# A change to a kernel

A Trainium2 kernel in raw Bass. Each change is traced through the code before it is run; then its result is given, and at the end why.

## The inputs

From the reference program:

~~~python
kernel_name = 'mk_hybrid_d2_jaxref_r8_c7c349'
~~~

The reference program's inputs, by name, type and shape:

~~~text
L0_attn_a_x: float32 [2, 1024, 256]
L0_attn_a_lora_start_indices: int32 [4]
L0_attn_a_Wq: float32 [256, 256]
L0_attn_a_Aq: float32 [4, 16, 256]
L0_attn_a_Bq: float32 [4, 256, 16]
L0_attn_a_Wk: float32 [256, 256]
L0_attn_a_Ak: float32 [4, 16, 256]
L0_attn_a_Bk: float32 [4, 256, 16]
L0_attn_a_Wv: float32 [256, 256]
L0_attn_a_Av: float32 [4, 16, 256]
L0_attn_a_Bv: float32 [4, 256, 16]
L0_attn_a_Wo: float32 [256, 256]
L0_attn_a_Ao: float32 [4, 16, 256]
L0_attn_a_Bo: float32 [4, 256, 16]
L0_attn_b_Wq: float32 [256, 256]
L0_attn_b_Wk: float32 [256, 256]
L0_attn_b_Wv: float32 [256, 256]
L0_attn_b_Wf: float32 [32, 256]
L0_attn_b_bf: float32 [32]
L0_attn_b_Wo: float32 [256, 256]
L0_ffn_lut: float32 [16]
L0_ffn_gate_idx: int32 [688, 256]
L0_ffn_up_idx: int32 [688, 256]
L0_ffn_down_idx: int32 [256, 688]
L1_attn_a_W_qkv: float32 [256, 768]
L1_attn_a_b_qkv: float32 [768]
L1_attn_a_W_out: float32 [256, 256]
L1_attn_a_b_out: float32 [256]
L1_attn_b_gamma: float32 [256]
L1_attn_b_beta: float32 [256]
L1_attn_b_W_in: float32 [256, 384]
L1_attn_b_b_in: float32 [384]
L1_attn_b_W_out: float32 [128, 256]
L1_attn_b_b_out: float32 [256]
L1_attn_b_W_skip: float32 [256, 256]
L1_attn_b_b_skip: float32 [256]
L1_ffn_W_fc: float32 [1024, 256]
L1_ffn_W_proj: float32 [256, 1024]
~~~

## The kernel

This version passes the check below. Parts that the changes do not touch are left out, as marked.

~~~python
from contextlib import ExitStack
import numpy as np
import concourse.bass as bass
from concourse import mybir
F32 = mybir.dt.float32
F32R = mybir.dt.float32r
BF16 = mybir.dt.bfloat16
I32 = mybir.dt.int32
ACT = mybir.ActivationFunctionType
ALU = mybir.AluOpType
AX = mybir.AxisListType.X
P = 128
BATCH, SEQ, DIM = 2, 1024, 256
TILES = SEQ // P
KD = DIM // P
CHUNK = 512
CHUNKS = SEQ // CHUNK
# ... lines 18 to 21 left out
INTER = 688
IT = -(-INTER // P)
# ... lines 24 to 27 left out
SCAN = 128
GH = 4
SLOTS = 4
PAIRS = [(0, 0), (0, 1), (0, 2), (1, 0), (1, 1), (2, 0)]
NP = len(PAIRS)
RUNS = [(0, 3), (3, 2), (5, 1)]
WHOLE, HALF_ROWS = 128, 64
# ... lines 35 to 40 stand in the diff
class Phase:
    def __init__(self, nc, old):
        self.nc, self.old, self.ctx, self.mine = nc, old, ExitStack(), []
    def sem(self, name):
        s = self.ctx.enter_context(self.nc.semaphore(name))
        self.mine.append(s)
        return s
# ... lines 48 to 60 left out
def build(nc, io, out, upto=99):
    old = []
    with ExitStack() as ctx:
        def sb(name, shape, dt=F32):
            return ctx.enter_context(nc.sbuf_tensor(name, shape, dt))
# ... lines 66 to 74 left out
        xnT = sb("xnT", [P, KD, SEQ])
# ... lines 76 to 97 left out
        wout = sb("wout", [P, DIM])
        wskip = sb("wskip", [P, KD, DIM])
        bin_ = sb("bin", [P, 3])
        gb = sb("gb", [P, 2, KD])
        bos = sb("bos", [P, 2, DIM])
        cs = sb("cs", [P, 2, SEQ])
# ... lines 104 to 110 stand in the diff
        adapter = sb("adapter", [LR, 1])
        starts = sb("starts", [LR, N_LORA], I32)
        lutb = sb("lutb", [P, LUT])
        ps = ctx.enter_context(nc.psum_tensor("ps", [P, 8, CHUNK], F32))
        with ExitStack() as part:
            psb_ = lambda name, shape, dt=F32: part.enter_context(nc.sbuf_tensor(name, shape, dt))
            arena_q, arena_k, probs = psb_("arena_q", [P, 8192]), psb_("arena_k", [P, 8192]), psb_("probs", [P, 4, 2, CHUNK])
        with ExitStack() as part:
            psb_ = lambda name, shape, dt=F32R: part.enter_context(nc.sbuf_tensor(name, shape, dt))
# ... lines 120 to 125 left out
        with ExitStack() as part:
            psb_ = lambda name, shape, dt=F32R: part.enter_context(nc.sbuf_tensor(name, shape, dt))
# ... lines 128 to 131 left out
        with ExitStack() as part:
            psb_ = lambda name, shape, dt=F32R: part.enter_context(nc.sbuf_tensor(name, shape, dt))
            x_hi, x_lo = psb_("x_hi", [P, KD, SEQ]), psb_("x_lo", [P, KD, SEQ])
            h_hi, h_lo = psb_("h_hi", [P, HT, SEQ]), psb_("h_lo", [P, HT, SEQ])
        with ExitStack() as part:
            psb_ = lambda name, shape, dt=F32: part.enter_context(nc.sbuf_tensor(name, shape, dt))
# ... lines 138 to 141 left out
        def psb(bank, rows, cols):
            return ps[0:rows, bank, :].bitcast(BF16)[:, 0:cols]
# ... lines 144 to 146 left out
        def lora(ph, name, room, banks):
            lora_ld, base_ld, masked, delta_ready, w_ready, chain = (
                ph.sem(f"{name}_{s}") for s in ("lora_ld", "base_ld", "masked", "delta_ready", "w_ready", "chain"))
            la, lb = (room[0:LR, i * 4 * DIM:(i + 1) * 4 * DIM].rearrange("p (a n) -> p a n", a=4) for i in range(2))
            def sp(sp):
                sp.dma_start(la, io["loraA"].rearrange("(a r) n -> r a n", r=LR)).then_inc(lora_ld, 16)
                sp.dma_start(lb, io["loraB"].rearrange("(a r) n -> r a n", r=LR)).then_inc(lora_ld, 16)
                sp.dma_start(wA[:].rearrange("p a k n -> p (a k) n"),
                             io["wA"].rearrange("(m p) n -> p m n", p=P)).then_inc(base_ld, 16)
            def dve_mask(dve):
                n_chain = [0]
                def settle(ins):
                    n_chain[0] += 1
                    ins.then_inc(chain, 1)
                    dve.wait_ge(chain, n_chain[0])
# ... lines 162 to 168 left out
            def pe(pe):
                pe.wait_ge(masked, 1)
                for a in range(4):
                    for k in range(KD):
                        mm = pe.matmul(ps[:, banks[a], k * DIM:(k + 1) * DIM], la[:, a, k * P:(k + 1) * P], lb[:, a, :],
                                       start=True, stop=True)
                    mm.then_inc(delta_ready, 1)
# ... lines 176 to 184 left out
        def prologue():
            with Phase(nc, old) as ph:
                ld_small, ld_idx, ld_fc, idx_clear, id_ready = [ph.sem(n) for n in ("ld_small", "ld_idx", "ld_fc", "idx_clear", "id_ready")]
                lut_parts, diag_ready, hit_ready, decoding, kept_hi, kept_lo, lo_stored = [
                    ph.sem(n) for n in ("lut_parts", "diag_ready", "hit_ready", "decoding", "kept_hi", "kept_lo", "lo_stored")]
                absd, tern, signs, tr_ready, tr_free = [ph.sem(n) for n in ("absd", "tern", "signs", "tr_ready", "tr_free")]
                block = ph.block()
                lo = lora(ph, "lora0", v_aug[:].rearrange("p t n -> p (t n)"), (0, 1, 2, 3))
                pos = attn_tok[:].rearrange("p a b -> p (a b)")
                neg = xnT[:].rearrange("p a b -> p (a b)")
                NG = 2048 // GROUP
                TERN_STEPS = 7
                def scales(m):
                    sc = u_sb[:, m, 0:256]
# ... lines 199 to 205 stand in the diff
                    ph.clear_old(sp)
                    sp.wait_ge(idx_clear, 1)
                    sp.dma_start(lutb[:], io["lut"].partition_broadcast(P)).then_inc(ld_idx, 16)
                    sp.dma_start(idf[:], io["id_f"]).then_inc(ld_idx, 16)
                    sp.dma_start(gate_up(idx), io["gu_idx"].rearrange("(k p) n -> p k n", p=P)).then_inc(ld_idx, 16)
                    di = down(idx)
                    sp.dma_start(di[:, 0:IT - 1, :], io["down_idx"][0:(IT - 1) * P, :].rearrange("(i p) n -> p i n", p=P)).then_inc(ld_idx, 16)
                    sp.dma_start(di[0:INTER - (IT - 1) * P, IT - 1, :], io["down_idx"][(IT - 1) * P:INTER, :]).then_inc(ld_idx, 16)
                    sp.dma_start(wraw[:, 0, :].rearrange("p (t n) -> p t n", t=HT),
                                 io["fc"].rearrange("(t p) n -> p t n", p=P)).then_inc(ld_fc, 16)
                    sp.dma_start(wraw[:, 1, :].rearrange("p (t n) -> p t n", t=KD),
                                 io["proj"].rearrange("(t p) n -> p t n", p=P)).then_inc(ld_fc, 16)
                    small = [(wB[:].rearrange("p a k n -> p (a k) n"), io["wB"].rearrange("(m p) n -> p m n", p=P)),
                             (wC[:].rearrange("p a k n -> p (a k) n"), io["wC"].rearrange("(m p) n -> p m n", p=P)),
                             (wf[:], io["wf"].rearrange("(k p) n -> p k n", p=P)),
                             (bf[:], io["bf"]),
                             (bqk[:].rearrange("p a b -> p (a b)"), io["bqk"]),
                             (bv[:], io["bv"].partition_broadcast(P)),
                             (bo[:], io["bo"].partition_broadcast(P)),
                             (win[:], io["win"].rearrange("(k p) n -> p k n", p=P)),
                             (wout[:], io["wout"]),
                             (wskip[:], io["wskip"].rearrange("(k p) n -> p k n", p=P)),
                             (bin_[:], io["bin"]),
                             (gb[:].rearrange("p a b -> p (a b)"), io["gb"]),
                             (bos[:, 0, :], io["bout"].partition_broadcast(P)),
# ... lines 231 to 236 stand in the diff
                             (masks_half[:].rearrange("p a r n -> p (a r n)").bitcast(F32), io["masks_half"])]
                    assert len(small) == N_SMALL
                    for dst, src in small:
                        sp.dma_start(dst, src).then_inc(ld_small, 16)
                    lo.sp(sp)
                    for r, (c0, n) in enumerate(rounds):
# ... lines 243 to 247 left out
                def _(pool):
# ... lines 249 to 251 left out
                    bc = lambda a: a.unsqueeze(2).to_broadcast([P, NG, GROUP])
# ... lines 253 to 263 left out
                def _(dve):
                    n_tern = [0]
                    def ternary(m, i):
# ... lines 267 to 281 left out
                        else:
# ... lines 283 to 286 left out
                            ins = dve.tensor_tensor(three(dst), three(wb[:, m, :]), bound.unsqueeze(2).to_broadcast([P, NG, GROUP]), op)
# ... lines 288 to 291 left out
                    steps = [(m, i) for m in range(2) for i in range(TERN_STEPS)]
# ... lines 293 to 299 left out
                    for r, (c0, n) in enumerate(rounds):
                        for v in range(LUT):
# ... lines 302 to 307 left out
                            if q % 2 == 1 and q > 14 and steps:
                                ternary(*steps.pop(0))
                    keep_lo(len(rounds) - 1)
                    for st in steps:
                        ternary(*st)
                    dve.wait_ge(idx_clear, 2)
                    dve.wait_ge(ld_small, 16 * N_SMALL)
# ... lines 315 to 317 left out
                def _(act):
# ... lines 319 to 321 left out
                    def diagonals(q):
                        if q >= 4:
                            act.wait_ge(decoding, q - 3)
                        for part, lut in enumerate((lut_hi, lut_lo)):
                            a = act.activation(diag[:, q % 4, part, :], idf[:], ACT.Copy, scale=lut[:, q % LUT:q % LUT + 1].bitcast(F32))
# ... lines 327 to 348 left out
                    for r in range(len(rounds)):
                        for v in range(LUT):
# ... lines 351 to 353 left out
                            if r == 0 and v >= 4 and v % 3 == 1:
                                m, step = (v - 4) // 6, (v - 4) // 3 % 2
                                if step == 0:
# ... lines 357 to 366 left out
                def _(pe):
                    for r, (c0, n) in enumerate(rounds):
                        for v in range(LUT):
# ... lines 370 to 375 left out
                            for part in range(2):
                                for b in range(3):
                                    m = min(CHUNK, n - b * CHUNK)
                                    mm = pe.matmul(ps[:, 3 * part + b, 0:m], diag[:, q % 4, part, :], hits[:, q % 3, b * CHUNK:b * CHUNK + m],
                                                   start=(v == 0), stop=(v == LUT - 1))
                            mm.then_inc(decoding, 1)
# ... lines 382 to 401 left out
        def row_tiles(ph, name, kind, w=None, bias=(), norms=1, split=None, before=None, row=None, hidden=None):
            LATE = 2 if norms == 2 else 3
            sem = lambda s: ph.sem(f"{name}_{s}")
            x_in = [sem(f"x_in{t}") for t in range(TILES)] if kind == "load" else None
            turned_in, attnT_ready, po_ready, x_new = sem("turned_in"), sem("attnT_ready"), sem("po_ready"), sem("x_new")
            chain, pt_ready, kept, rest_kept, biased, stored = (
                sem(s) for s in ("chain", "pt_ready", "kept", "rest_kept", "biased", "stored"))
            var_ready, sd_ready, n_ready = ([sem(f"{s}{j}") for j in range(2)] for s in ("var_ready", "sd_ready", "n_ready"))
# ... lines 410 to 414 left out
            def sp(sp):
                if kind == "load":
                    xi = io["x"][bass.ds(row, 1), :, :].rearrange("o (t p) n -> p (o t) n", p=P)
# ... lines 418 to 433 left out
            def pe(pe, next_job=lambda pe, i: None, late=None):
# ... lines 435 to 440 left out
                def project(t):
# ... lines 442 to 449 left out
                    elif kind == "lut":
                        rows = [min(P, INTER - i * P) for i in range(IT)]
                        parts = [(h[0:r, i, tok], down(wp)[0:r, i, :]) for i, r in enumerate(rows)
# ... lines 453 to 455 left out
                    else:
                        parts = [(yT[:, tok], wout[:])] + [(xnT[:, k, tok], wskip[:, k, :]) for k in range(KD)]
                    for i, (lhsT, rhs) in enumerate(parts):
                        mm = pe.matmul(po, lhsT, rhs, start=(i == 0), stop=(i == len(parts) - 1))
                    mm.then_inc(po_ready, 1)
# ... lines 461 to 482 left out
            def dve(dve, next_job=lambda dve, i: None, late=None):
                n_chain = [0]
                def settle(ins):
                    n_chain[0] += 1
                    ins.then_inc(chain, 1)
                    dve.wait_ge(chain, n_chain[0])
# ... lines 489 to 539 left out
            def act(act, next_job=lambda act, i: None, late=None):
# ... lines 541 to 549 left out
                def keep_out(t):
# ... lines 551 to 554 left out
                    if norms == 2:
                        for k in range(KD):
                            a = act.activation(uT[:, k, tok], ps[:, 4 + t % 2, (2 + k) * P:(3 + k) * P], ACT.Identity,
                                               scale=gb[:, 0, k:k + 1], bias=gb[:, 1, k:k + 1])
# ... lines 559 to 578 left out
        def lut_hidden(ph, name, before):
            wlo_loaded, gu_ready, silu_ready, h_ready, hi_ready, lo_ready = (
                ph.sem(f"{name}_{s}") for s in ("wlo_loaded", "gu_ready", "silu_ready", "h_ready", "hi_ready", "lo_ready"))
            jobs = [(i, c) for c in range(CHUNKS) for i in range(IT)]
            bank = lambda n: (6, 0, 2)[n % 3]
# ... lines 584 to 591 left out
            def pe_job(pe, n):
# ... lines 593 to 605 left out
                for g in range(2):
                    for at, (k, wp, xp) in enumerate(parts):
                        mm = pe.matmul(ps[0:r, bank(n) + g, :], gate_up(wp)[:, k, g * INTER + i * P:g * INTER + i * P + r],
                                       xp[:, k, tok], start=(at == 0), stop=(at == len(parts) - 1))
                mm.then_inc(gu_ready, 1)
            def act_job(act, n):
                if n < len(jobs):
# ... lines 613 to 617 left out
                    act.activation(h_ring[0:r, n % 4, :], ps[0:r, bank(n), :], ACT.Silu).then_inc(silu_ready, 1)
# ... lines 619 to 639 left out
        def tern_hidden(ph, name, before):
            f_ready, relu_ready, h_ready, hi_ready, lo_ready, sq_ready, added, summed, ms_ready, root_ready, scale_ready = (
                ph.sem(f"{name}_{s}") for s in ("f_ready", "relu_ready", "h_ready", "hi_ready", "lo_ready", "sq_ready", "added",
                                                "summed", "ms_ready", "root_ready", "scale_ready"))
            jobs = [(m, c) for c in range(CHUNKS) for m in range(HT)]
            bank = lambda n: (2, 3, 6)[n % 3]
# ... lines 646 to 657 left out
            def pe_job(pe, n):
                if n < len(jobs):
# ... lines 660 to 667 left out
                    for i, (k, xp) in enumerate(parts):
                        mm = pe.matmul(ps[:, bank(n), :], w1T[:, k, m * P:(m + 1) * P], xp[:, k, c * CHUNK:(c + 1) * CHUNK],
                                       start=(i == 0), stop=(i == len(parts) - 1))
                    mm.then_inc(f_ready, 1)
                for c in range(CHUNKS):
                    if n == HT * (c + 1) + LAG - 1:
# ... lines 674 to 676 left out
                        for t in range(per):
                            mm = pe.matmul(ps[:, SUMS, c * per + t:c * per + t + 1], total[:, t * P:(t + 1) * P], onesf[:, 0:1],
                                           start=True, stop=True)
                        mm.then_inc(summed, 1)
            def act_job(act, n):
                if n < len(jobs):
# ... lines 683 to 686 left out
                    act.activation(r_ring[:, n % 2, :], ps[:, bank(n), :], ACT.Relu).then_inc(relu_ready, 1)
# ... lines 688 to 700 left out
            def dve_job(dve, n):
                if n < len(jobs):
# ... lines 703 to 705 left out
                    dve.scalar_tensor_tensor(out=h_ring[:, n % 4, :], in0=ps[:, bank(n), :], scalar=0.0, in1=r_ring[:, n % 2, :],
# ... lines 707 to 714 left out
                for c in range(CHUNKS):
                    if n == HT * (c + 1) + LAG - 1:
                        of = slice(c * per, (c + 1) * per)
                        dve.wait_ge(summed, c + 1)
                        dve.tensor_scalar(rms[:, 0, of], ps[:, SUMS, of], 1.0 / HIDDEN, float(np.finfo(np.float32).eps),
# ... lines 720 to 722 left out
            def pool(pool):
                for n, (m, c) in enumerate(jobs):
                    if m == 0:
                        continue
# ... lines 727 to 737 left out
        def scan(ph, before):
            g_ready, gate_done, one_minus, ab_ready, h_ready, y_ready = (
                ph.sem(f"scan_{s}") for s in ("g_ready", "gate_done", "one_minus", "ab_ready", "h_ready", "y_ready"))
# ... lines 741 to 745 left out
            def pe_job(pe, n):
# ... lines 747 to 753 left out
                for k in range(KD):
                    mm = pe.matmul(ps[:, banks[c][e], :], win[:, k, e * SCAN:(e + 1) * SCAN],
                                   uT[:, k, c * CHUNK:(c + 1) * CHUNK], start=(k == 0), stop=(k == KD - 1))
                mm.then_inc(g_ready, 1)
# ... lines 758 to 784 left out
        def plan(rows):
            per_tile = GH * rows // P
            PASS1 = []
            for half in range(2):
                for t in range(4 * half, TILES):
                    n = min(P * (t + 1) - CHUNK * half, CHUNK)
                    per = min(CHUNK // n, per_tile)
                    for slot in range(0, per_tile, per):
                        for side in range(P // rows):
                            PASS1.append((half, n, side, slot, per, t, t // 4 == half))
            PASS2 = [(c, j) for c in range(CHUNKS) for j in range(4 * (c + 1))]
            AHEAD, TURN_LAG = 0.17, 3
            width = [(c + 1) * CHUNK - max(c * CHUNK, j * P) for c, j in PASS2]
            ends = [(sum(width[:k]) + width[k] * (i + 1) / 4) / sum(width) for k in range(len(PASS2)) for i in range(4)]
            DEAL = [[[] for _ in range(4)] for _ in PASS2]
            EARLY = 0
# ... lines 801 to 806 left out
            last = max(i for i in range(4 * len(PASS2)) if (1, len(PASS1) - 1) in DEAL[i // 4][i % 4])
            TURN_MAX = last + TURN_LAG
# ... lines 809 to 811 left out
            for n in range(1, len(JOBS) + 1):
                ORDER += [("qk", n)] if n < len(JOBS) else []
                ORDER += [("rot", n - 1)]
# ... lines 815 to 829 left out
            pl = Plan()
            pl.rows, pl.per_tile, pl.masks = rows, per_tile, masks_whole if rows == WHOLE else masks_half
            pl.PASS1, pl.PASS2, pl.DEAL, pl.EARLY, pl.TURN_MAX = PASS1, PASS2, DEAL, EARLY, TURN_MAX
            pl.JOBS, pl.FIRST, pl.ORDER, pl.START, pl.p1_bank, pl.p1_before = JOBS, FIRST, ORDER, START, p1_bank, p1_before
            pl.pairs = [(0, 1), (2, 3)] if rows == WHOLE else [(0, 2), (1, 3)]
            return pl
        def attention(ph, name, d, w, before, ffn, scale=1.0, q_scale=None, rope=False, bias=False, gates=False, rows=WHOLE):
            pl = plan(rows)
            sides, per_tile, masks = P // rows, pl.per_tile, pl.masks
            PASS1, PASS2, DEAL, EARLY, TURN_MAX = pl.PASS1, pl.PASS2, pl.DEAL, pl.EARLY, pl.TURN_MAX
            JOBS, FIRST, ORDER, START, p1_bank, p1_before = pl.JOBS, pl.FIRST, pl.ORDER, pl.START, pl.p1_bank, pl.p1_before
            used = SLOTS * per_tile * SEQ // 2
            mparts = mparts_sb[:].rearrange("p (s r n) -> p s r n", s=sides, r=3)
            aug_q, aug_k = (a[:, 0:used].bitcast(BF16).rearrange("p (s h t) -> p s h t", s=SLOTS, h=per_tile)
                            for a in (arena_q, arena_k))
            heads = DIM // d
            groups = heads // GH
# ... lines 847 to 849 left out
            m_row = rows - 3 if gates else data
            gate_row = m_row - 3
            pad = gate_row - data
            rows1, rows2 = m_row, m_row + 3
            sem = lambda s: ph.sem(f"{name}_{s}")
            (p_ready, f_ready, r_ready, cos_ready, roped, src_ready, cast1, rem1, cast2, rem2, v_ready, v_kept,
             z_ready, ones, gact, gdve, gstored) = (
                sem(s) for s in ("p_ready", "f_ready", "r_ready", "cos_ready", "rope", "src_ready", "cast1", "rem1", "cast2",
                                 "rem2", "v_ready", "v_kept", "z_ready", "ones", "gact", "gdve", "gstored"))
            stored = [sem(f"stored{b}") for b in range(3)]
            loaded = [sem(f"loaded{s}") for s in range(SLOTS)]
# ... lines 861 to 868 stand in the diff
            two = lambda a: a.rearrange("p (b n) -> p b n", b=2)
            stage, stage_t = probs[:].rearrange("p a b n -> p (a b n)"), attn_tok[:].rearrange("p t n -> p (t n)")
            f, fcos, fsin, fsrc = (two(stage[:, i * 1024:(i + 1) * 1024]) for i in range(4))
            if not rope:
                fsrc = f
# ... lines 874 to 879 stand in the diff
            g_log, g_min, g_cum = (stage[0:32, i * SEQ:(i + 1) * SEQ] for i in (1, 2, 3))
            g_rem = g_log
            g_pt = arena_k[0:32, 8192 - 1536:8192].bitcast(BF16).rearrange("p (r n) -> p r n", r=3)
            def sp(sp):
                def store(n):
                    a, dt, c = JOBS[n]
# ... lines 886 to 890 left out
                def load(g):
                    s, dt, h0 = g % SLOTS, g * GH // in_tile, g * GH % in_tile
                    if g >= SLOTS:
                        sp.wait_ge(p2_ready, 2 * len(PASS2) * (g - SLOTS + 1))
                    flat = lambda a: a.rearrange("p h t -> p (h t)")
                    for side in range(sides):
                        r0, at = side * rows, h0 + side * per_tile
                        src = lambda a: parts_d[a, dt].rearrange("r (e h) t -> r e h t", h=in_tile)[:, :, at:at + per_tile, :]
                        for part, (r, n) in enumerate(RUNS):
                            if sides > 1:
                                one = src(0)[part].rearrange("e h t -> e (h t)")
                                sp.dma_start(flat(aug_q[r0 + r * d:r0 + (r + n) * d, s, :, :]),
                                             one.unsqueeze(0).to_broadcast([n, d, per_tile * SEQ])).then_inc(loaded[s], 16)
                            else:
                                for copy in range(r, r + n):
                                    sp.dma_start(flat(aug_q[copy * d:(copy + 1) * d, s, :, :]),
                                                 src(0)[part].rearrange("e h t -> e (h t)")).then_inc(loaded[s], 16)
                            sp.dma_start(flat(aug_k[r0 + r * d:r0 + (r + n) * d, s, :, :]),
                                         src(1)[0:n].rearrange("r e h t -> (r e) (h t)")).then_inc(loaded[s], 16)
                    if gates:
# ... lines 911 to 914 left out
                        for side in range(sides):
                            at = g * GH + side * per_tile
                            sp.dma_start(aug_k[side * rows + gate_row:side * rows + gate_row + 3, s, :, :],
                                         cparts_d[:, at:at + per_tile, :]).then_inc(loaded[s], 16)
                def fill_rows():
                    if ffn:
                        sp.wait_ge(before.po_ready, TILES)
                    for side in range(sides):
                        r0 = side * rows
                        const = lambda i, n: io["fill"][i:i + 1, 0:used].to_broadcast([n, used])
                        sp.dma_start(arena_k[r0 + m_row:r0 + m_row + 3, 0:used], const(0, 3)).then_inc(filled, 16)
                        if gates:
                            sp.dma_start(arena_k[r0 + data:r0 + gate_row, 0:used], const(1, pad)).then_inc(filled, 16)
                            sp.dma_start(arena_q[r0 + data:r0 + m_row, 0:used], const(0, pad + 3)).then_inc(filled, 16)
                def place(g):
                    sp.wait_ge(mT_ready, g + 1)
                    for side in range(sides):
                        if sides == 1:
                            dst, src = aug_q[m_row:m_row + 3, g % SLOTS, :, :], mT[0:96, g % 2, :]
                        else:
                            dst, src = aug_q[m_row + side * rows:m_row + side * rows + 3, g % SLOTS, :, :], mT[48 * side:48 * side + 48, g % 2, :]
# ... lines 936 to 948 left out
                for g in range(groups):
                    if g + 1 < groups:
                        place(g + 1)
                    if g + SLOTS < groups:
                        load(g + SLOTS)
            def pool(pool):
                pool.memset(vh[:, :, :, 0:1], 1.0).then_inc(ones, 1)
                pool.wait_ge(ones, 1)
                if rope:
                    for n, (a, dt, c) in enumerate(JOBS):
                        pool.wait_ge(f_ready, n + 1)
                        if n >= 2:
# ... lines 961 to 966 stand in the diff
                    before.wait_turned(pe, (c + 1) * TILES // CHUNKS)
                if n >= 2:
                    pe.wait_ge(f_ready, n - 1)
                for k in range(KD):
                    mm = pe.matmul(ps[:, QK + n % 2, :], w[:, a, k, dt * P:(dt + 1) * P], xnT[:, k, c * CHUNK:(c + 1) * CHUNK],
                                   start=(k == 0), stop=(k == KD - 1))
                mm.then_inc(p_ready, 1)
            def act_project(act, n):
# ... lines 975 to 982 left out
                if a == 0 and q_scale is not None:
                    kw["scale"] = q_scale
                act.activation(f[:, n % 2], ps[:, QK + n % 2, :], ACT.Identity, **kw).then_inc(f_ready, 1)
            def pe(pe, skip):
# ... lines 987 to 993 left out
                def pass1(g, b):
                    half, n, side, slot, per, t, masked = PASS1[b]
                    i = n_blocks[0]
                    n_blocks[0] += 1
                    s, r0 = g % SLOTS, side * rows
                    if b == 0:
                        pe.wait_ge(loaded[s], 16 * n_load * (g // SLOTS + 1))
                    if i == 0:
                        pe.wait_ge(filled, 16 * sides * (3 if gates else 1))
# ... lines 1003 to 1006 left out
                    bank = ps[:, ring_bank(), 0:per * n].rearrange("p (h n) -> p h n", h=per)
                    for h in range(per):
                        mm = pe.matmul(bank[:, h, :], aug_q[r0:r0 + rows1, s, slot + h, t * P:(t + 1) * P],
                                       aug_k[r0:r0 + rows1, s, slot + h, half * CHUNK:half * CHUNK + n],
                                       start=(h == 0), stop=(h == per - 1 and not masked), skip_group_check=True)
                    if masked:
                        for r in range(sides):
                            later = masks[r0:r0 + rows, 1, r, r * rows:P]
                            mm = pe.matmul(bank[:, :, n - P + r * rows:n], masks[r0:r0 + rows, 0, r, :],
                                           later.unsqueeze(1).to_broadcast([rows, per, P - r * rows]),
                                           start=False, stop=(r == sides - 1), skip_group_check=True)
                    mm.then_inc(p1_ready, 1)
                def pass2(g, k, pair):
                    c, j = PASS2[k]
                    s, q0 = g % SLOTS, max(c * CHUNK, j * P)
                    N = (c + 1) * CHUNK - q0
                    if k == 0 and pair == 0:
                        pe.wait_ge(placed[g % 2], 16 * sides * (g // 2 + 1))
                    i = n2[0]
                    n2[0] += 1
                    if i >= 2:
                        pe.wait_ge(exp_done, i - 1)
                    bank = 2 + 2 * (i % 2)
                    def scores(a):
# ... lines 1031 to 1049 stand in the diff
                    q0 = max(c * CHUNK, j * P)
                    N = (c + 1) * CHUNK - q0
# ... lines 1052 to 1057 stand in the diff
                        pe.wait_ge(clean, 1)
# ... lines 1059 to 1065 stand in the diff
                    bank = ring_bank()
                    for t in range(4):
                        tr = pe.transpose(ps[:, bank, t * P:(t + 1) * P], u_sb[:, c, t * P:(t + 1) * P], idf[:])
                    tr.then_inc(turned, 1)
                def turn_max(g):
                    pe.wait_ge(mp_ready, g + 1)
                    if g == 0:
                        pe.wait_ge(v_kept, TILES)
                    bank = ring_bank() if g else MISC
                    pe.transpose(psb(bank, 96, P), mparts_sb[:], idb[:]).then_inc(turned, 1)
                def gate_scores():
                    before.wait_turned(pe, TILES)
                    for c in range(CHUNKS):
                        for k in range(KD):
                            mm = pe.matmul(ps[0:32, V + c, :], wf[:, k, :], xnT[:, k, c * CHUNK:(c + 1) * CHUNK],
                                           start=(k == 0), stop=(k == KD - 1))
                        mm.then_inc(z_ready, 1)
                def rotate(n):
# ... lines 1084 to 1088 left out
                    pe.matmul(ps[:, ROT + n % 2, :], rot[:], f[:, n % 2], start=True, stop=True).then_inc(r_ready, 1)
                def token_values(t):
# ... lines 1091 to 1095 left out
                    for k in range(KD):
                        mm = pe.matmul(ps[:, V + t % 2, 0:DIM], xnT[:, k, t * P:(t + 1) * P], w[:, 2, k, :],
                                       start=(k == 0), stop=(k == KD - 1))
                    mm.then_inc(v_ready, 1)
                for what, n in ORDER[skip:]:
# ... lines 1101 to 1104 left out
                    elif what == "rot" and rope:
# ... lines 1106 to 1108 left out
                    elif what == "max":
                        pass1(0, n)
                turn_max(0)
                for b in range(EARLY):
                    pass1(1, b)
                pe.wait_ge(p1_free, START)
# ... lines 1115 to 1121 stand in the diff
                            elif place == 2 and prev[0] >= 0:
                                values(*prev)
                            for ahead, b in DEAL[k][place]:
                                if g + ahead < groups:
# ... lines 1126 to 1135 stand in the diff
                n2 = [0]
                def cast_hi(n):
                    act.wait_ge(src_ready if rope else f_ready, n + 1)
                    if n >= 3:
                        act.wait_ge(stored[n % 3], 16 * (n // 3))
                    act.activation(pt[n % 3][:, 0], fsrc[:, n % 2], ACT.Copy).then_inc(cast1, 1)
# ... lines 1142 to 1150 left out
                def gate_logs():
# ... lines 1152 to 1155 left out
                    act.activation(g_log, g_log, ACT.Exp, scale=-1.0).then_inc(gact, 1)
                    act.wait_ge(gact, 2)
                    act.activation(g_log, g_log, ACT.Ln, bias=1.0).then_inc(gact, 1)
                for what, n in ORDER[skip:]:
                    if what == "qk":
                        act_project(act, n)
                    elif what == "rot":
# ... lines 1163 to 1172 left out
                def keep(g, c):
                    act.wait_ge(pv_done, g * len(PASS2) + 4 * (1 + 2 * c))
                    if 2 * g + c >= 2:
                        act.wait_ge(normed, 2 * g + c - 1)
                    act.activation(u_sb[:, c, :], ps[:, ACC, :], ACT.Copy).then_inc(u_ready, 1)
                for g in range(groups):
                    for k, (c, j) in enumerate(PASS2):
                        N = (c + 1) * CHUNK - max(c * CHUNK, j * P)
                        for pair in range(2):
# ... lines 1182 to 1194 stand in the diff
                n1, n_blocks, n_chain, n_turned = [0], [0], [0], [0]
                def settle(ins):
                    n_chain[0] += 1
                    ins.then_inc(chain, 1)
                    dve.wait_ge(chain, n_chain[0])
                def maxima(g, b):
                    half, n, side, slot, per, t, masked = PASS1[b]
                    bank, h0 = p1_bank(n1[0]), side * per_tile + slot
# ... lines 1203 to 1205 left out
                    dve.tensor_reduce(mx[:, g % 2, half, t, h0:h0 + per],
                                      ps[:, bank, 0:per * n].rearrange("p (h n) -> p h n", h=per), AX, ALU.max).then_inc(p1_free, 1)
                def minus_max(g):
# ... lines 1209 to 1215 left out
                    nm_view, nres_view = (a[:].rearrange("p (s h) t -> p s (h t)", s=sides) for a in (nm, nres))
# ... lines 1217 to 1220 left out
                def keep_max(g):
                    n_turned[0] += 1
                    dve.wait_ge(turned, n_turned[0])
                    bank = p1_bank(n1[0]) if g else MISC
                    if g >= 2:
                        dve.wait_ge(placed[g % 2], 16 * sides * (g // 2))
                    dve.tensor_copy(mT[0:96, g % 2, :], psb(bank, 96, P)).then_inc(mT_ready, 1)
# ... lines 1228 to 1231 left out
                def normalise(g, c):
# ... lines 1233 to 1240 left out
                    dve.tensor_tensor(dst, o[:, :, :, 1:M], rec[:].unsqueeze(3).to_broadcast([P, 4, GH, d]), ALU.mult).then_inc(normed, 1)
                    dve.wait_ge(normed, 2 * g + c + 1)
                    dve.engine_nop().then_inc(p1_free, 1)
                def source(n):
                    c = JOBS[n][2]
                    dve.wait_ge(r_ready, n + 1)
                    dve.tensor_tensor(fsin[:, n % 2], ps[:, ROT + n % 2, :], cs[:, 1, c * CHUNK:(c + 1) * CHUNK],
# ... lines 1248 to 1287 left out
                for what, n in ORDER:
                    if what == "rot" and rope:
# ... lines 1290 to 1301 left out
                dve.memset(ps[:, ACC, :], 0.0).then_inc(clean, 1)
# ... lines 1303 to 1306 left out
                for g in range(groups):
                    for k in range(len(PASS2)):
                        for place in range(4):
                            for ahead, b in DEAL[k][place]:
                                if g + ahead < groups:
                                    maxima(g + ahead, b)
                                    if b == len(PASS1) - 1:
# ... lines 1314 to 1322 stand in the diff
            st.sp, st.pool, st.pe_project, st.act_project, st.pe, st.act = sp, pool, pe_project, act_project, pe, act
            st.dve = dve
            return st
        EARLY_JOBS = 2
        def attention_segment(name, first_rows, d, w, ffn=False, row=None, **kw):
            with Phase(nc, old) as ph:
                r1 = row_tiles(ph, f"{name}_r1", **first_rows, split=(lx_hi, lx_lo) if ffn else None, row=row)
# ... lines 1330 to 1372 left out
        def last_segment(row):
            with Phase(nc, old) as ph:
# ... lines 1375 to 1380 left out
                lo = lora(ph, "lora", xnT[:].rearrange("p k n -> p (k n)"), (4, 5, 2, 3))
# ... lines 1382 to 1435 left out
        with nc.Fori(0, BATCH) as row:
            segments = [
                lambda: attention_segment("attA", {"kind": "load"}, 16, wA, row=row, scale=0.25, rope=True),
                lambda: attention_segment("attB", {"kind": "attn", "w": wA}, 8, wB, ffn=True, q_scale=8.0 ** -0.5, gates=True, rows=HALF_ROWS),
                lambda: attention_segment("attC", {"kind": "attn", "w": wB}, 16, wC, ffn=True, scale=0.25, bias=True),
# ... lines 1441 to 1450 left out
def constants():
    d = 16
    pos = np.arange(SEQ, dtype=np.float32)
    inv = np.float32(10000.0) ** (-np.arange(0, d, 2, dtype=np.float32) / np.float32(d))
    ang = pos[None, :] * inv.astype(np.float32)[:, None]
    cos, sin = np.cos(ang).astype(np.float32), np.sin(ang).astype(np.float32)
    in_tile = P // d
    cs = np.concatenate([np.repeat(cos, 2 * in_tile, 0), np.repeat(sin, 2 * in_tile, 0)], axis=1)
    rot = np.zeros((P, P), np.float32)
    for e in range(0, d, 2):
        for h in range(in_tile):
            rot[(e + 1) * in_tile + h, e * in_tile + h] = -1.0
            rot[e * in_tile + h, (e + 1) * in_tile + h] = 1.0
# ... lines 1464 to 1473 stand in the diff
def lay_out(i):
    g = {k: np.asarray(v) for k, v in i.items()}
    a, b, c, s = (lambda n, p=p: g[p + n] for p in ("L0_attn_a_", "L0_attn_b_", "L1_attn_a_", "L1_attn_b_"))
    T = lambda m: np.ascontiguousarray(m.T)
    col = lambda v: np.ascontiguousarray(v.reshape(-1, P).T)
    hd = DIM // 16
    def eh(m, d):
        return np.swapaxes(m.reshape(-1, KD, P // d, d), 2, 3).reshape(m.shape)
# ... lines 1482 to 1484 left out
    arrays = {
        "x": g["L0_attn_a_x"],
        "wA": np.concatenate([eh(T(a(f"W{n}")), hd) if n in "qk" else T(a(f"W{n}")) for n in "qkvo"]),
        "loraA": np.concatenate([a(f"A{n}").reshape(LR, DIM) for n in "qkvo"]),
        "loraB": np.concatenate([eh(lb(n), hd) if n in "qk" else lb(n) for n in "qkvo"]),
        "starts": a("lora_start_indices"),
        "wB": np.concatenate([eh(T(b(f"W{n}")), 8) if n in "qk" else T(b(f"W{n}")) for n in "qkvo"]),
        "wf": T(b("Wf")), "bf": b("bf").reshape(-1, 1),
        "lut": g["L0_ffn_lut"],
        "gu_idx": np.concatenate([T(g["L0_ffn_gate_idx"]), T(g["L0_ffn_up_idx"])], axis=1),
        "down_idx": T(g["L0_ffn_down_idx"]),
        "wC": np.concatenate([eh(w3[:, :, n, :].reshape(DIM, DIM), hd) for n in range(2)]
                             + [w3[:, :, 2, :].reshape(DIM, DIM), c("W_out")]),
        "bqk": np.concatenate([col(eh(b3[:, n].reshape(-1), hd)) for n in range(2)], axis=1),
        "bv": b3[:, 2].reshape(-1), "bo": c("b_out"),
        "gb": np.concatenate([col(s("gamma")), col(s("beta"))], axis=1),
# ... lines 1501 to 1505 left out
    return {k: np.ascontiguousarray(v) for k, v in arrays.items()}
def kernel(**inputs):
# ... lines 1508 to 1511 left out
    io = {n: nc.dram_tensor(f"in_{n}", v.shape, mybir.dt.from_np(v.dtype), kind="ExternalInput").ap() for n, v in arrays.items()}
    out = nc.dram_tensor("out_x", (BATCH, SEQ, DIM), F32, kind="ExternalOutput").ap()
    build(nc, io, out)
    r = run_bass_kernel_spmd(nc, [{f"in_{n}": v for n, v in arrays.items()}], core_ids=[0])
    return r.results[0]["out_x"]
~~~

## The check

Each version is built for the chip and then run in the instruction-level simulator with its race detector on. The run must end, and the outputs must be finite and agree with the reference within bounds. A version can fail by a data race, a semaphore race, a deadlock, NaN or inf, wrong values, a read of memory that it has not written, or a refusal by the build. The simulator fills memory that was never written with NaN and refuses most reads of bytes that still belong to an earlier tile.

## Change 1, to the kernel above

~~~diff
--- before.py
+++ after.py
@@ -35,6 +35,7 @@
 P1_RING = (0, 1, 7)
 RING = 8192
 NEG = -1e30
+KEEP = 3e38
 ONE_PAIR = float(np.array(0x3F803F80, np.uint32).view(np.float32))
 class Stage:
     attnT_ready = None
@@ -104,7 +105,8 @@
         rot = sb("rot", [P, P])
         idf = sb("idf", [P, P])
         idb = sb("idb", [P, P], BF16)
-        masks_whole, masks_half = (sb(f"masks{rows}", [P, 3, P // rows, P], BF16) for rows in (WHOLE, HALF_ROWS))
+        masks_whole, masks_half = (sb(f"masks{rows}", [P, 2, P // rows, P], BF16) for rows in (WHOLE, HALF_ROWS))
+        causal = sb("causal", [P, P])
         onesf = sb("onesf", [P, 2])
         row_no = sb("row_no", [LR, 1])
         pick_row = sb("pick_row", [LR, 8])
@@ -199,7 +201,7 @@
                     return (sc[:, 0:NG], sc[:, NG:NG + NG // 2].bitcast(BF16),
                             sc[:, 2 * NG:3 * NG], sc[:, 3 * NG:4 * NG], sc[:, 4 * NG:5 * NG])
                 rounds = [(c0, min(ROUND, NL - c0)) for c0 in range(0, NL, ROUND)]
-                N_SMALL = 20
+                N_SMALL = 21
                 TR = 6
                 @block.sync
                 def _(sp):
@@ -231,6 +233,7 @@
                              (bos[:, 1, :], io["bskip"].partition_broadcast(P)),
                              (cs[:].rearrange("p a b -> p (a b)"), io["cs"]),
                              (rot[:], io["rot"]),
+                             (causal[:], io["causal"]),
                              (adapter[:], io["adapter"]),
                              (starts[:], io["starts"].partition_broadcast(LR)),
                              (masks_whole[:].rearrange("p a r n -> p (a r n)").bitcast(F32), io["masks_whole"]),
@@ -861,8 +864,8 @@
             placed = [sem(f"placed{s}") for s in range(2)]
             filled, p1_ready, p1_free, mp_ready, turned, mT_ready = (
                 sem(s) for s in ("filled", "p1_ready", "p1_free", "mp_ready", "turned", "mT_ready"))
-            p2_ready, exp_done, pv_done, u_ready, normed, chain, clean = (
-                sem(s) for s in ("p2_ready", "exp_done", "pv_done", "u_ready", "normed", "chain", "clean"))
+            cut, p2_ready, exp_done, pv_done, u_ready, normed, chain, clean = (
+                sem(s) for s in ("cut", "p2_ready", "exp_done", "pv_done", "u_ready", "normed", "chain", "clean"))
             vh = v_aug[:, :, 0:heads * M].rearrange("p t (h e) -> p t h e", e=M)
             n_load = sides * (2 * len(RUNS) + (1 if gates else 0)) if sides > 1 else NP + len(RUNS)
             QK, ROT, V, ACC, MISC = 2, 4, 6, 6, 7
@@ -874,6 +877,9 @@
             rem = u_sb
             pt = [a.bitcast(BF16).rearrange("p (r n) -> p r n", r=3)
                   for a in (stage_t[:, 0:768], stage_t[:, 768:1536], un[:].rearrange("p b n -> p (b n)"))]
+            extra = xnT[:].rearrange("p k (a n) -> p k a n", a=2)
+            prob = lambda i: probs[:, i % 6] if i % 6 < 4 else extra[:, i % 6 - 4]
+            cuts = lambda steps: 2 * sum(1 for n in range(steps) if PASS2[n % len(PASS2)][1] >= 4 * PASS2[n % len(PASS2)][0])
             def wait_stored(eng, jobs):
                 for b in range(3):
                     eng.wait_ge(stored[b], 16 * len(range(b, jobs, 3)))
@@ -961,6 +967,15 @@
                             pool.wait_ge(src_ready, n - 1)
                         pool.tensor_tensor(fcos[:, n % 2], f[:, n % 2], cs[:, 0, c * CHUNK:(c + 1) * CHUNK],
                                            ALU.mult).then_inc(cos_ready, 1)
+                for step in range(groups * len(PASS2)):
+                    c, j = PASS2[step % len(PASS2)]
+                    if j < 4 * c:
+                        continue
+                    for pair in range(2):
+                        i = 2 * step + pair
+                        pool.wait_ge(exp_done, i + 1)
+                        p = prob(i)[:, :, 0:P]
+                        pool.tensor_tensor(p, p, causal[:].unsqueeze(1).to_broadcast([P, 2, P]), ALU.min).then_inc(cut, 1)
             def pe_project(pe, n):
                 a, dt, c = JOBS[n]
                 if n < 4:
@@ -1031,19 +1046,9 @@
                         h = pl.pairs[pair][a]
                         r0, slot = h // per_tile * rows, h % per_tile
                         return pe.matmul(ps[:, bank + a, 0:N], aug_k[r0:r0 + rows2, s, slot, j * P:(j + 1) * P],
-                                         aug_q[r0:r0 + rows2, s, slot, q0:q0 + N], start=True, stop=(j < 4 * c))
-                    def mask(a, r):
-                        r0 = pl.pairs[pair][a] // per_tile * rows
-                        return pe.matmul(ps[:, bank + a, 0:(r + 1) * rows], masks[r0:r0 + rows, 0, r, :],
-                                         masks[r0:r0 + rows, 2, r, 0:(r + 1) * rows], start=False, stop=(r == sides - 1))
-                    mm = scores(0)
-                    if sides == 1 and j >= 4 * c:
-                        mask(0, 0)
+                                         aug_q[r0:r0 + rows2, s, slot, q0:q0 + N], start=True, stop=True)
+                    scores(0)
                     mm = scores(1)
-                    if j >= 4 * c:
-                        for r in range(sides):
-                            for a in ((1,) if sides == 1 else (0, 1)):
-                                mm = mask(a, r)
                     mm.then_inc(p2_ready, 1)
                 def values(g, k):
                     c, j = PASS2[k]
@@ -1052,6 +1057,8 @@
                     step = g * len(PASS2) + k
                     chunk = 2 * g + c
                     pe.wait_ge(exp_done, 2 * step + 2)
+                    if j >= 4 * c:
+                        pe.wait_ge(cut, cuts(step + 1))
                     if j == 0 and chunk >= 1:
                         pe.wait_ge(u_ready, chunk)
                     if step == 0:
@@ -1059,7 +1066,7 @@
                     for h in range(GH):
                         pair, a = next((p, hs.index(h)) for p, hs in enumerate(pl.pairs) if h in hs)
                         mm = pe.matmul(ps[32 * h:32 * h + M, ACC, q0 - c * CHUNK:CHUNK], vh[:, j, g * GH + h, :],
-                                       probs[:, 2 * (step % 2) + pair, a, 0:N], start=(j == 0), stop=(j == 4 * c + 3))
+                                       prob(2 * step + pair)[:, a, 0:N], start=(j == 0), stop=(j == 4 * c + 3))
                     mm.then_inc(pv_done, 1)
                 def turn_out(g, c):
                     pe.wait_ge(u_ready, 2 * g + c + 1)
@@ -1115,7 +1122,7 @@
                 pe.wait_ge(mT_ready, 1)
                 for g in range(groups):
                     for k in range(len(PASS2)):
-                        prev = (g, k - 1) if k else (g - 1, len(PASS2) - 1)
+                        prev = (g, k - 2) if k >= 2 else (g - 1, len(PASS2) + k - 2)
                         for place in range(4):
                             if place < 2:
                                 pass2(g, k, place)
@@ -1126,10 +1133,11 @@
                                     pass1(g + ahead, b)
                             if 4 * k + place == TURN_MAX and g + 1 < groups:
                                 turn_max(g + 1)
-                        if k == 5:
+                        if k == 6:
                             turn_out(g, 0)
-                        if k == 1 and g:
+                        if k == 2 and g:
                             turn_out(g - 1, 1)
+                values(groups - 1, len(PASS2) - 2)
                 values(groups - 1, len(PASS2) - 1)
                 turn_out(groups - 1, 1)
             def act(act, skip):
@@ -1182,13 +1190,13 @@
                             i = n2[0]
                             n2[0] += 1
                             act.wait_ge(p2_ready, i + 1)
-                            if i >= 4 and pair == 0:
-                                act.wait_ge(pv_done, g * len(PASS2) + k - 1)
+                            if i >= 6 and pair == 0:
+                                act.wait_ge(pv_done, g * len(PASS2) + k - 2)
                             b = 2 + 2 * (i % 2)
-                            act.activation(probs[:, i % 4, :, 0:N], ps[:, b:b + 2, 0:N], ACT.Exp, scale=scale).then_inc(exp_done, 1)
-                        if k == 4:
+                            act.activation(prob(i)[:, :, 0:N], ps[:, b:b + 2, 0:N], ACT.Exp, scale=scale).then_inc(exp_done, 1)
+                        if k == 5:
                             keep(g, 0)
-                        if k == 0 and g:
+                        if k == 1 and g:
                             keep(g - 1, 1)
                 keep(groups - 1, 1)
             def dve(dve):
@@ -1314,9 +1322,9 @@
                                         minus_max(g + ahead)
                             if 4 * k + place == TURN_MAX and g + 1 < groups:
                                 keep_max(g + 1)
-                        if k == 5:
+                        if k == 6:
                             normalise(g, 0)
-                        if k == 1 and g:
+                        if k == 2 and g:
                             normalise(g - 1, 1)
                 normalise(groups - 1, 1)
             st = Stage()
@@ -1464,10 +1472,10 @@
     later = np.triu(np.ones((P, P)), 1)
     def masks(rows):
         pieces = [np.tile(m.reshape(P // rows, rows, P).swapaxes(0, 1), (P // rows, 1, 1))
-                  for m in (np.eye(P), later * NEG, later.T * NEG)]
+                  for m in (np.eye(P), later * NEG)]
         bits = np.stack(pieces, axis=1).astype(np.float32).view(np.uint32) + np.uint32(0x8000)
         return np.ascontiguousarray((bits >> 16).astype(np.uint16).reshape(P, -1).view(np.float32))
-    return {"cs": cs.astype(np.float32), "rot": rot, "id_f": np.eye(P, dtype=np.float32),
+    return {"cs": cs.astype(np.float32), "rot": rot, "causal": np.triu(np.full((P, P), KEEP, np.float32)), "id_f": np.eye(P, dtype=np.float32),
             "masks_whole": masks(WHOLE), "masks_half": masks(HALF_ROWS),
             "fill": np.repeat(np.array([[ONE_PAIR], [0.0]], np.float32), RING, 1),
             "adapter": np.repeat(np.arange(N_LORA, dtype=np.float32), RANK).reshape(LR, 1)}
~~~

### Trace

1. The hunks in order:
 - `KEEP = 3e38` is added.
 - The masks shrink from `[P, 3, ...]` to `[P, 2, ...]`, and `causal` `[P, P]` F32 is added.
 - `N_SMALL` goes from 20 to 21, with one more DMA for `causal`.
 - Semaphore `cut` is added.
 - `extra` views `xnT` as two more probability slots. `prob(i)` picks among six slots, and `cuts` counts masked steps.
 - Pool gets a min loop over masked steps, waiting on `exp_done` and incrementing `cut`.
 - `pass2` loses its mask matmuls, and both scores carry `stop=True`.
 - `values` waits on `cut` and reads `prob`.
 - `values` lags two steps instead of one. `turn_out` moves to k == 6 and k == 2, with an extra final `values`.
 - ACT reuse changes from four slots to six, and `keep` moves to k == 5 and k == 1.
 - DVE `normalise` moves to k == 6 and k == 2.
 - `masks()` drops its third piece, and `causal` joins the constants.

2. Space and DMA shapes. Whole masks go from 768 to 512 bytes per partition and half masks from 1536 to 1024, which frees 768. `causal` takes 512, so usage falls. The host packs 2·1·128 bf16 as 128 floats and 2·2·128 as 256 floats, equal to the bitcast destinations. The list gains one entry, and `assert len(small) == N_SMALL` holds at 21. The DVE wait `16 * N_SMALL` becomes 336. The merge of constants into `arrays` is left out.

3. Does anything still use mask piece 2? `pass1` reads pieces 0 and 1 only. The removed `mask(a, r)` was the sole printed reader of piece 2.

4. Orientation of `causal`. In `scores`, `aug_k[..., j*P:(j+1)*P]` is stationary, so output partitions are keys and columns are queries from `q0`. For j >= 4c, q0 = max(512c, 128j) = 128j, so columns 0:128 are the diagonal tile. `np.triu(np.full(...))` holds 3e38 where query >= key and 0 below. Min keeps the causal entries and their diagonal and zeroes the others. Later columns are all causal. Since the last tile has N = 128, `0:P` always lies inside the written N columns.

5. Masked scores now reach Exp unmasked. Their maximum came from `pass1`, whose masks remain, so a future key can exceed it. With `gates`, decay accumulates over up to 127 later keys. At about 0.7 per key that is near 88, so Exp may write +inf. Does that spread? `ALU.min` of +inf with 0 is 0, where a multiply would have given NaN. PE reads the tile only after the min. No NaN follows; whether an intermediate inf is itself reported is not shown.

6. Slots. `xnT` is `[P, 2, 1024]`; `p k (a n) -> p k a n` gives `[P, 2, 2, 512]`, and `extra[:, 0]` is `[P, 2, 512]` F32, the same shape and dtype as `probs[:, i]`. For i = 0..3 the slots are unchanged, i = 4 and 5 use `xnT`, and i = 6 returns to `probs[:, 0]`.

7. Is `xnT` dead when ACT writes slot 4? Its attention readers are `pe_project`, `token_values` and `gate_scores`, all on PE before the group loop. ACT at i = 4 waits `p2_ready >= 5`, an increment on a later PE matmul. The Trainium skill's TensorE page states that matmuls start and complete in program order. Those reads are therefore finished. `p_ready`, `v_ready` and `z_ready` consumers also precede. At the far end, the next phase rewrites `xnT`; its opening lines are left out, but these slots are live only inside the phase, as `probs` is.

8. Reuse of a slot. At step s, pair 0, i = 2s >= 6, ACT waits `pv_done >= s - 2`, which covers values of steps 0 to s-3. Slot i % 6 was last used at i-6, step s-3. First case: s = 3 waits 1, so step 0 has been read. Group 1, k = 0, s = 12: waits 10, so step 9. Last step of four groups, s = 47: waits 45, so step 44. Pair 1 follows the same wait. The Pool write of step s-3 is covered because `values` waited on `cut` before incrementing `pv_done`.

9. Counting `cut`. PASS2 has 4 + 8 = 12 steps; masked are k = 0..3 and 8..11. Pool increments twice per masked step. `cuts(1)` = 2, `cuts(4)` = 8, `cuts(9)` = 10, `cuts(12)` = 16, `cuts(24)` = 32. Pool does steps in the same order, and step 0 gives 2. No other increment feeds it. Pool waits `exp_done >= i + 1`, so ACT has written that slot. A GpSimd instruction's semaphore marks all eight cores done, per the Trainium skill's GPSIMD page, and the tile sits in SBUF, which Pool may access.

10. Pool's neighbours. In attA the rope loop comes first, its `fcos` products feeding jobs that all precede `pass2`. The min loop follows, so it cannot block them.

11. Lag of two. k = 0 in group 0: `prev` = (-1, 10), skipped; k = 1 gives (-1, 11), skipped; k = 2 gives (0, 0). Group 1: k = 0 runs (0, 10), k = 1 runs (0, 11), k = 2 runs (1, 0). The end adds steps 10 and 11 of the last group. Every step runs once and in order.

12. Cycle between ACT and PE? ACT at step s needs values(s-3), issued by PE at step s-1 after its two `pass2` calls. The second of those waits `exp_done >= 2s-2`, meaning exps through step s-2, which ACT finishes before step s. values(s-3) also needs Pool on older exps. No cycle.

13. `keep(g, 0)` now follows exps of k = 5 and needs `pv_done` 12g+4, that is values(3), issued by PE at k = 5. values(4), with j == 0, waits `u_ready >= 2g+1` at k = 6, after that keep. The accumulator bank is not restarted early. `keep(g-1, 1)` at k = 1 needs 12g, reached by values(11) at PE k = 1; values(g, 0) at k = 2 waits `u_ready` 2g. At the tail, two values calls bring 12·groups before the last keep.

14. Ring and `turned` order. PE calls `turn_out` at the ends of k = 6 and k = 2; DVE calls `normalise` at the same ends. `turn_max`/`keep_max` sit at the same `4 * k + place` on both. If the last maxima fall before k = 6's end, both sides see that order, and likewise if after. `p1_bank(n1[0])` stays aligned with `ring_bank()`. `keep(g, 0)` waits `normed >= 2g-1`, supplied by normalise(g-1, 0), long past.

15. Removed matmuls. Each score bank is now one closed group, start and stop both True, with `p2_ready` on scores(1), completing after scores(0). PSUM banks 2 to 5 are still guarded by `exp_done >= i - 1`.

16. No printed line leads to a certain failure. The riskiest access is ACT's write of slots 4 and 5 over `xnT`, closed by `act.wait_ge(p2_ready, i + 1)` behind all printed PE reads. The main residual risk is an intermediate +inf in attB, which the min against 0 removes. The forecast is a pass.

Verdict before the run: it passes the check (chance of passing: 77 in 100).

### Result

The version was refused by the build.

~~~text
AssertionError: tensor_tensor on nc.gpsimd: min with in0 dt.float32, in1 dt.float32 and out dt.float32 has no Pool-engine datapath: with a floating-point out the Pool engine runs only pow, or add, subtract and mult on floating-point inputs (neuron-cc: NCC_IBIR766 "the Pool engine only supports pow/add/subtract/mult for float TensorTensor", or NCC_IXCG966 / NCC_IXCG083 when in0 is a 32- or 64-bit integer); use nc.vector.tensor_tensor
  line 1446, in <lambda>: lambda: attention_segment("attA", {"kind": "load"}, 16, wA, row=row, scale=0.25, rope=True),
  line 1351, in attention_segment: @block.gpsimd
  line 1354, in _: att.pool(pool)
  line 978, in pool: pool.tensor_tensor(p, p, causal[:].unsqueeze(1).to_broadcast([P, 2, P]), ALU.min).then_inc(cut, 1)
~~~

## Trying a fix

The message points at line 978, reached from `att.pool(pool)`: `pool.tensor_tensor(p, p, causal..., ALU.min)` has float32 in both inputs and the output. With a floating-point output `tensor_tensor` on the Pool engine runs only `pow`, or `add`, `subtract` and `mult` on floating-point inputs, so this added instruction is refused while attA, the first segment, is built. This repair clips on an engine that has float `min`, still between `exp_done` and `cut`. A Pool `mult` by a 0/1 mask would turn +inf, possible before the clip in attB, into NaN. The Vector engine keeps `min`, but its queue also serves `maxima`, `keep_max` and `normalise`. The cut of step k therefore belongs at the end of iteration k, two PE iterations before `values` reads that step.

~~~diff
--- before.py
+++ after.py
@@ -968,13 +968,13 @@
                         pool.tensor_tensor(fcos[:, n % 2], f[:, n % 2], cs[:, 0, c * CHUNK:(c + 1) * CHUNK],
                                            ALU.mult).then_inc(cos_ready, 1)
-                for step in range(groups * len(PASS2)):
-                    c, j = PASS2[step % len(PASS2)]
-                    if j < 4 * c:
-                        continue
-                    for pair in range(2):
-                        i = 2 * step + pair
-                        pool.wait_ge(exp_done, i + 1)
-                        p = prob(i)[:, :, 0:P]
-                        pool.tensor_tensor(p, p, causal[:].unsqueeze(1).to_broadcast([P, 2, P]), ALU.min).then_inc(cut, 1)
+            def cut_future(dve, step):
+                c, j = PASS2[step % len(PASS2)]
+                if j < 4 * c:
+                    return
+                for pair in range(2):
+                    i = 2 * step + pair
+                    dve.wait_ge(exp_done, i + 1)
+                    p = prob(i)[:, :, 0:P]
+                    dve.tensor_tensor(p, p, causal[:].unsqueeze(1).to_broadcast([P, 2, P]), ALU.min).then_inc(cut, 1)
             def pe_project(pe, n):
                 a, dt, c = JOBS[n]
@@ -1323,4 +1323,5 @@
                             if 4 * k + place == TURN_MAX and g + 1 < groups:
                                 keep_max(g + 1)
+                        cut_future(dve, g * len(PASS2) + k)
                         if k == 6:
                             normalise(g, 0)
~~~

The refused Pool instruction is gone, and `cut` keeps its counts and order. The new risk is a cycle through the Vector queue. Exp of step k needs `values(k - 3)`, whose cut was issued three iterations earlier, and PE reaches `pass2` of step k without later maxima, so none appears. An overflow to +inf in attB, or a fault in the six slots or the longer lag, could still show. Chance of passing: 77 in 100.

The patched version produced NaN or inf.

~~~text
NonfiniteError: dt.float32@ps_set+1024:[[4096, 128], [1, 1024]]_acted has 14076 nonfinite elements, 10.7391357421875%
~~~

### A second try, on top of the first

The Pool refusal is gone, and a second fault that it hid now shows: the first forecast took an intermediate +inf for harmless. Offset 1024 of `ps` is bank 2, and 1024 columns are two whole banks, so the `Exp` of an even i with N = 512 is refused. 14076 of 131072 elements is 10.739 %. Two diagonal tiles hold 2 · 8128 = 16256 future entries, 12.4 %, so the count is about 87 % of those. The likely segment is attB, where the gate decay lifts future keys far above the maximum from `pass1`. The removed score masks kept them out, and a `min` after `Exp` is too late. Scores can be cut in PSUM, between `p2_ready` and `Exp`, with NEG below the diagonal. That still adds no mask matmul.

~~~diff
--- before.py
+++ after.py
@@ -974,6 +974,7 @@
                 for pair in range(2):
                     i = 2 * step + pair
-                    dve.wait_ge(exp_done, i + 1)
-                    p = prob(i)[:, :, 0:P]
+                    dve.wait_ge(p2_ready, i + 1)
+                    b = 2 + 2 * (i % 2)
+                    p = ps[:, b:b + 2, 0:P]
                     dve.tensor_tensor(p, p, causal[:].unsqueeze(1).to_broadcast([P, 2, P]), ALU.min).then_inc(cut, 1)
             def pe_project(pe, n):
@@ -1058,6 +1059,4 @@
                     chunk = 2 * g + c
                     pe.wait_ge(exp_done, 2 * step + 2)
-                    if j >= 4 * c:
-                        pe.wait_ge(cut, cuts(step + 1))
                     if j == 0 and chunk >= 1:
                         pe.wait_ge(u_ready, chunk)
@@ -1191,4 +1190,6 @@
                             n2[0] += 1
                             act.wait_ge(p2_ready, i + 1)
+                            if j >= 4 * c:
+                                act.wait_ge(cut, cuts(g * len(PASS2) + k) + pair + 1)
                             if i >= 6 and pair == 0:
                                 act.wait_ge(pv_done, g * len(PASS2) + k - 2)
@@ -1477,5 +1478,6 @@
         bits = np.stack(pieces, axis=1).astype(np.float32).view(np.uint32) + np.uint32(0x8000)
         return np.ascontiguousarray((bits >> 16).astype(np.uint16).reshape(P, -1).view(np.float32))
-    return {"cs": cs.astype(np.float32), "rot": rot, "causal": np.triu(np.full((P, P), KEEP, np.float32)), "id_f": np.eye(P, dtype=np.float32),
+    causal = (np.triu(np.full((P, P), KEEP)) + later.T * NEG).astype(np.float32)
+    return {"cs": cs.astype(np.float32), "rot": rot, "causal": causal, "id_f": np.eye(P, dtype=np.float32),
             "masks_whole": masks(WHOLE), "masks_half": masks(HALF_ROWS),
             "fill": np.repeat(np.array([[ONE_PAIR], [0.0]], np.float32), RING, 1),
~~~

Future scores become -1e30 before `Exp`, which gives 0 for them as the old masks did. PE reuses a bank after `exp_done`, which now follows `cut`, so the in-place write is ordered. `pass2` of step s needs only cuts of step s - 1, issued before any later maxima, so no cycle appears. The six slots and the longer lag remain unproved by a run. Chance of passing: 82 in 100.

The patched version passed the check.

The pass confirms that cutting scores in PSUM before `Exp` removes the second fault; the patch cures both for the check, though it was not run on a chip. The score masks of `pass2` stay off PE, but the cut leaves Pool, and `Exp` on masked steps now waits for the Vector engine. The second cause says that "the first forecast took an intermediate +inf for harmless"; the forecast of the first try had named it as a risk that "could still show", and step 5 of the trace had left open whether an inf is reported.

## Why change 1 failed

The deciding rule is the builder's own list of Pool operations, and it goes by operator and dtype together. `causal`, `probs` and `xnT` all take the F32 default, so the added `min` fell outside the list. Before the change nothing asked Pool for it: PE put NEG into the scores, and the printed rope loop's float product uses `ALU.mult`, which is on the list.

The second fault has its own rule: the check wants finite values from each `Exp`, so a later `min` that would remove an infinity comes too late. The maximum subtracted from a score is taken over the causal keys alone, and it bounds no future key. The old mask matmuls ran inside the score's accumulation group, ahead of `p2_ready`, so `Exp` met a future key only with NEG added.

On a chip. The build refuses this version, so no program exists and nothing reaches a chip.

The trace in hindsight. Step 9 went wrong. It closed the new instruction with "the tile sits in SBUF, which Pool may access". That checks the memory and never the operation against the engine. The printed line shows the engine and the operator, and the defaults of `sb` and `psb_` give the dtypes. The float Pool `tensor_tensor` printed in the passing kernel uses `ALU.mult`, so `min` there was a new operator with nothing vouching for it. Step 16's "No printed line leads to a certain failure" was therefore false as well.

Step 5 came close to the second fault. It saw that an unmasked future score could overflow, and it left open whether an intermediate inf is itself reported. Its 0.7 per key made that a borderline case, and step 16 then counted on the min to remove it. The run of the first try reported 14076 nonfinite elements in one `Exp`, a count that fits most of the future entries of two diagonal tiles; the message names neither their places nor the segment. The recounted numbers in steps 2, 8, 9, 12 and 13 hold for change 1.

To carry over. When a change puts an elementwise instruction on Pool, check the operator together with the operand dtypes, not just the memory: with a floating-point output, `tensor_tensor` there accepts only pow, or add, subtract and mult on floating-point inputs, so min is refused by the build. When a change moves a mask behind `Exp`, on whatever engine, check that `Exp` of the unmasked input cannot overflow, since the check reports an inf that a later instruction would have removed.
